# A change to a kernel

A Trainium2 kernel in raw Bass. Each change is traced through the code before it is run; then its result is given, and at the end why.

## The inputs

The reference program's inputs, by name, type and shape:

~~~text
x: float32 [16, 64, 512]
ctx_1024: float32 [16, 1601, 512]
L0_xattn_Wq: float32 [512, 512]
L0_xattn_bq: float32 [512]
L0_xattn_Wkv: float32 [512, 1024]
L0_xattn_bkv: float32 [1024]
L0_xattn_Wout: float32 [512, 512]
L0_xattn_bout: float32 [512]
L0_attn_Wq: float32 [512, 512]
L0_attn_Wk: float32 [512, 512]
L0_attn_Wv: float32 [512, 512]
L0_attn_Wo: float32 [512, 512]
L0_ffn_w1: float32 [8, 2048, 512]
L0_ffn_w2: float32 [8, 512, 1024]
L0_ffn_router_w: float32 [8, 512]
~~~

## The kernel

This version passes the check below. Parts that the changes do not touch are left out, as marked.

~~~python
# ... lines 1 to 4 stand in the diff
F32R = mybir.dt.float32r
U32 = mybir.dt.uint32
I32 = mybir.dt.int32
ALU = mybir.AluOpType
ACT = mybir.ActivationFunctionType
AX = mybir.AxisListType
P = 128
B, LQ, D = 16, 64, 512
# ... lines 13 to 17 left out
NT = B * LQ
TT = NT // P
# ... lines 20 to 26 left out
CHUNK_MAX = CHUNK_W[-1]
TAIL = LC - (JT - 1) * P
E, INTER = 8, 1024
IT = INTER // P
# ... lines 31 to 43 stand in the diff
X_STORES = 16 * (TT + SPARE // P)
ZERO_PIECES = -(-(E * REGION + BLOCK) // (ZERO_ROWS * (B - 1)))
SCRATCH = 4096
WC = 2
# ... lines 48 to 61 left out
LAST_OF_CHUNK = [max(n for n, u in enumerate(UNITS) if u[1] == c) for c in range(CHUNKS)]
# ... lines 63 to 67 left out
START_LAST_OF_CHUNK = [max(n for n, u in enumerate(START) if u[1] == c) for c in range(CHUNKS)]
START_K_WHOLE = [START.index(("K", LAST, p // 2)) for p in range(PAIRS)]
FIRST_SCORES = NU - 3
K_WHOLE = [UNITS.index(("K", CHUNKS - 1, p // 2)) for p in range(PAIRS)]
def pair_of_unit(n):
    return next(p for p in range(PAIRS) if n in sum(AT[p], []))
def positive(value):
    return not isinstance(value, int) or value > 0
def build(nc, x, ctx, wq, bq, wk, wv, bk, bv, wout, bout, lwq, lwk, lwv, lwo, router, w1, w2, out):
    q_parts = nc.dram_tensor("q_parts", (2, D, NT), F32, kind="Internal").ap()
    attn_t = nc.dram_tensor("attn_t", (D, NT), F32, kind="Internal").ap()
    inv_t = nc.dram_tensor("inv_t", (B, PAIRS, 2, LQ), F32, kind="Internal").ap()
    rows_in = nc.dram_tensor("rows_in", ((B - 1) * ZERO_PIECES * ZERO_ROWS, D), F32, kind="Internal").ap()
    slips = nc.dram_tensor("slips", (E * REGION + BLOCK, 2), U32, kind="Internal").ap()
# ... lines 82 to 87 left out
def cross_attention(nc, ident, x, ctx, wq, bq, wk, wv, bk, bv, q_parts, attn_t, inv_t, rows_in):
    with ExitStack() as mem:
        def sb(name, shape, dt=F32):
            return mem.enter_context(nc.sbuf_tensor(name, shape, dt))
# ... lines 92 to 128 left out
        xn_t = v_room[:, 0:DT * NT].rearrange("p (t n) -> p t n", t=DT)
        wk_raw = v_room[:, DT * NT:DT * (NT + D)].rearrange("p (t d) -> p t d", t=DT)
# ... lines 131 to 146 left out
        q_stored = [[sem(f"q_{part}_stored{i}") for i in range(2)] for part in ("hi", "lo")]
# ... lines 148 to 189 left out
        def later(b, par, p, steps):
            if p + steps < PAIRS:
                return b, par, p + steps
            return None if isinstance(b, int) and b == B - 1 else (b + 1, 1 - par, p + steps - PAIRS)
        def splits_at(b, p, kv):
            found = []
            for c in range(CHUNKS):
# ... lines 197 to 199 left out
                if kv and free_at == PAIRS and p == 0 and not (isinstance(b, int) and b == 0):
# ... lines 201 to 203 left out
        def _(sp):
# ... lines 205 to 271 left out
            for n in range(NQ):
# ... lines 273 to 275 left out
                for part, (done, buf) in enumerate(((q_hi_done, q_hi), (q_lo_done, q_lo))):
                    sp.wait_ge(done, n + 1)
                    sp.dma_start(q_parts[part, g * P:(g + 1) * P, half * BANK:(half + 1) * BANK],
                                 buf[n % 2].bitcast(F32)).then_inc(q_stored[part][n % 2], 16)
            for part in range(2):
                for i in range(2):
                    sp.wait_ge(q_stored[part][i], NQ // 2 * 16)
# ... lines 283 to 292 left out
        def _(pool):
            def split_ctx(b, c, ks):
# ... lines 295 to 299 left out
                nc.gpsimd.tensor_tensor(ctx_lo[c % 2][:, 0:w], ctx_raw[c % 2][:, 0:w],
                                        ctx_hi[c % 2][:, 0:w].bitcast(F32), ALU.subtract).then_inc(ctx_lo_done, 1)
# ... lines 302 to 310 left out
            def batch(b, par, kv):
                chunks = CHUNKS * (b + 1) + (2 if isinstance(b, int) and b == 0 else 1)
                for p in range(PAIRS):
# ... lines 314 to 318 left out
                    nc.gpsimd.tensor_tensor(v_parts[:, :, 1, :], v[par][:, :, 64 * p:64 * p + 64],
                                            v_parts[:, :, 0, :].bitcast(F32), ALU.subtract).then_inc(v_lo_done, 1)
# ... lines 321 to 344 left out
        def _(dve):
# ... lines 346 to 364 left out
            def outputs(n, p):
# ... lines 366 to 370 left out
                nc.vector.tensor_tensor(o_mid[:], ps_o[0:64, 0], o_low[:], ALU.add).then_inc(o_step, 1)
                dve.wait_ge(o_step, 2 * n + 2)
                nc.vector.tensor_tensor(o_t[64 * s:64 * s + 64, g, :], ps_o[0:64, 1], o_mid[:], ALU.add).then_inc(o_done, 1)
            def divide(batches):
# ... lines 375 to 378 left out
                nc.vector.tensor_tensor(both, both, rows_inv, ALU.mult).then_inc(o_scaled, 1)
# ... lines 380 to 382 left out
            def guard(n, p):
                q = p % 2
                dve.wait_ge(scores_done, n + 1)
                nc.vector.tensor_reduce(row_max[:, q:q + 1], ps_s[:, S0:S0 + LC], AX.X, ALU.max).then_inc(max_done, 1)
# ... lines 387 to 394 left out
            def rest(n, g, kv):
                m, k, j = rows(TG[g][0]), len(TG[g]), TG[g][0]
                dve.wait_ge(pt_hi_done, n * NG + g + 1)
                nc.vector.tensor_tensor(probs_t[0:m, j:j + k, 1, :], ps_turned[kv][g][0:m, 0:k, :],
                                        probs_t[0:m, j:j + k, 0, :].bitcast(F32), ALU.subtract).then_inc(pt_lo_done, 1)
# ... lines 400 to 428 left out
            def rest_of_values():
                dve.wait_ge(w_hi_done, DT + 1)
                nc.vector.tensor_tensor(wv_lo[:], wv_raw, wv_hi[:].bitcast(F32), ALU.subtract).then_inc(w_lo_done, 1)
            def norm_x():
# ... lines 433 to 438 left out
                nc.vector.tensor_scalar(std[:], mean_var[:, :, 1], LN_EPS, None, ALU.add).then_inc(var_done, 1)
# ... lines 440 to 442 left out
                for t in range(TT):
                    nc.vector.tensor_scalar(xs[:, t, :], xs[:, t, :], mean_var[:, t, 0:1], rstd[:, t:t + 1],
                                            ALU.subtract, ALU.mult).then_inc(xn_done, 1)
            def rest_of_query(n):
# ... lines 447 to 449 left out
                nc.vector.scalar_tensor_tensor(
                    out=q_lo[n % 2], in0=ps_s[:, n % 4 * BANK:(n % 4 + 1) * BANK], scalar=bq_sb[:, n // 2:n // 2 + 1],
                    in1=q_hi[n % 2].bitcast(F32), op0=ALU.add, op1=ALU.subtract).then_inc(q_lo_done, 1)
# ... lines 453 to 455 left out
            nc.vector.tensor_tensor(ctx_lo[0][:, 0:DT * CHUNK_W[0]], ctx_raw[0][:, 0:DT * CHUNK_W[0]],
                                    ctx_hi[0][:, 0:DT * CHUNK_W[0]].bitcast(F32), ALU.subtract).then_inc(ctx_lo_done, 1)
# ... lines 458 to 676 left out
class Tail:
    def __init__(self, nc, mem):
        def sb(name, shape, dt=F32):
            return mem.enter_context(nc.sbuf_tensor(name, shape, dt))
# ... lines 681 to 713 left out
        room("block_room", [(f"kv_blocks{i}", [P, DT, 2, P + DT], F32) for i in range(2)],
             [(f"{n}{i}", [P, BLOCK], F32) for n in ("silu", "y") for i in range(2)])
        room("att_room", [(f"att{i}", [P, D], F32) for i in range(2)] + [(f"att_t{i}", [P, DT, P], F32) for i in range(2)],
             [("down", [P, RB, D], F32)])
# ... lines 718 to 729 left out
def finish_rows(nc, eng, m, r, then, sems):
# ... lines 731 to 733 left out
    nc.vector.tensor_scalar(m.xn[:, r, :], m.x2[:, r, :], m.mean_var[:, r, 0:1], m.rstd[:, r:r + 1],
                            ALU.subtract, ALU.mult).then_inc(xn_done, 1)
def start_rows(nc, eng, m, t, source_ready, then, sems):
# ... lines 737 to 740 left out
    nc.vector.tensor_scalar(m.std[:, t:t + 1], m.mean_var[:, t, 1:2], LN_EPS, None, ALU.add).then_inc(var_done, 1)
SPLIT = ("lwq", "lwk", "lwv")
def output_projection(nc, ident, m, x, attn_t, wout, bout, lwq, lwk, lwv, lwo, router):
    with ExitStack() as stage:
# ... lines 745 to 762 left out
        def _(sp):
            sp.dma_start(wout_sb[:], wout.rearrange("(t p) n -> p t n", p=P)).then_inc(w_loaded["wout"], 16)
            for i in range(4):
                part = slice(i * NT // 4, (i + 1) * NT // 4)
                sp.dma_start(o_t[:, :, part], attn_t.rearrange("(g p) n -> p g n", p=P)[:, :, part]
# ... lines 768 to 793 left out
        def _(pool):
            for i, name in enumerate(SPLIT):
                pool.wait_ge(w_hi_done, i + 1)
                nc.gpsimd.tensor_tensor(m.at[name + "_lo"][:], w_raw[name], m.at[name + "_hi"][:].bitcast(F32),
                                        ALU.subtract).then_inc(w_lo_done, 1)
        @block.vector
        def _(dve):
            steps = [0]
            def then(ins):
                steps[0] += 1
                ins.then_inc(step, 1)
                dve.wait_ge(step, steps[0])
            def add_bias(t):
                dve.wait_ge(x_loaded[t // 2], 16)
                nc.vector.tensor_tensor(xs[:, t, :], xs[:, t, :], m.bout_sb[:], ALU.add).then_inc(x_biased, 1)
            def ready(t):
# ... lines 810 to 813 left out
                nc.vector.tensor_tensor(m.x2[:, t, :], ps[t % 2][:], xs[:, t, :], ALU.add).then_inc(x_added, 1)
# ... lines 815 to 818 left out
            for t in range(TT + 3):
                if t <= TT:
                    norm_rows(nc, dve, m, t, ready, then, norm_sems)
                if t >= 3:
                    r = t - 3
                    dve.wait_ge(xn_hi_done, r + 1)
                    nc.vector.tensor_tensor(xn_lo[:, :, r * P:(r + 1) * P],
                                            ps[2 + r % 2][:].rearrange("p (k c) -> p k c", k=DT),
                                            xn_hi[:, :, r * P:(r + 1) * P].bitcast(F32), ALU.subtract
# ... lines 828 to 849 left out
def attend_route_and_experts(nc, ident, m, rows_in, slips, w1, w2, out):
    with ExitStack() as mem:
        def sb(name, shape, dt=F32):
            return mem.enter_context(nc.sbuf_tensor(name, shape, dt))
# ... lines 854 to 872 left out
        before = sb("before", [P, P], F32R)
        ones = sb("ones", [P, P], F32R)
        region_base = sb("region_base", [P, E])
        limit = sb("limit", [P, E, REGION_BLOCKS])
        slot_no = sb("slot_no", [P, E])
# ... lines 878 to 883 stand in the diff
        last_row = sb("last_row", [P, 1])
        two_pairs = sb("two_pairs", [P, 1])
        pair_from = sb("pair_from", [P, PAIRS_MAX])
# ... lines 887 to 897 left out
        over = sb("over", [P, E, REGION_BLOCKS - 1])
        up_to = sb("up_to", [P, E, E])
        end = sb("end", [P, E])
        past = sb("past", [P, EXTRA, E - 1])
        skip = sb("skip", [P, E - 1])
        slot_f = sb("slot_f", [P, E - 1 + EXTRA])
        row_f = sb("row_f", [P, E - 1 + EXTRA])
        pair_f = sb("pair_f", [P, PAIRS_MAX])
        pairs_f = sb("pairs_f", [P, 1])
        slot_expert = sb("slot_expert", [1, E - 1 + EXTRA], I32)
        slot_row = sb("slot_row", [1, E - 1 + EXTRA], I32)
# ... lines 909 to 911 left out
        counts = sb("counts", [P, E])
# ... lines 913 to 920 left out
        w2_hi, w2_lo, y_hi, y_lo, down = (m.at[n] for n in ("w2_hi", "w2_lo", "y_hi", "y_lo", "down"))
# ... lines 922 to 926 left out
        slot_slips = [sb(f"slot_slips{i}", [P, RB, 2], U32) for i in range(2)]
        ps_pair = [mem.enter_context(nc.psum_tensor(f"ps_pair{i}", [P, 2, BANK], F32)) for i in range(2)]
        ps_one = [mem.enter_context(nc.psum_tensor(f"ps_one{i}", [P, BANK], F32)) for i in range(4)]
        ps_kv, ps_heads = ps_pair
        ps_v, ps_ks, ps_proj, ps_turn = ps_one
        ps_up, ps_d = ps_pair, ps_one[0:RB]
        ps_r = ps_turn[:].rearrange("p (k c) -> p k c", k=DT)
        first_turned = [bank[:].rearrange("p (k c) -> p k c", k=DT) for bank in (ps_v, ps_proj, ps_turn)]
        def turned_rows(s, r):
            return first_turned[r] if isinstance(s, int) and s == 0 else ps_r
# ... lines 937 to 948 left out
        pool_consts, rank_consts = sem("pool_consts"), sem("rank_consts")
# ... lines 950 to 956 left out
        x_stored, added, marked = sem("x_stored"), sem("added"), sem("marked")
# ... lines 958 to 963 left out
        up_done, silu_done, y_done, y_hi_done, y_lo_done = sem("up"), sem("silu"), sem("y"), sem("y_hi"), sem("y_lo")
        parts_done, down_free = sem("down_parts"), sem("down_free")
# ... lines 966 to 973 left out
        def over_slots(engine, slot):
            for k in range(E - 1):
                slot(k, k % 2, False, WIDTH[k])
            engine.wait_ge(tables_done, 5)
            pairs = engine.value_load(slot_pairs[0:1, 0:1], min_val=0, max_val=PAIRS_MAX)
            with engine.Fori(0, PAIRS_MAX) as i:
                with engine.If(i < pairs):
                    slot(i * 2 + E - 1, 1, False, BLOCK)
                    slot(i * 2 + E, 0, False, BLOCK)
            slot(pairs * 2 + E - 1, 1, True, WIDTH[E - 1])
            return pairs * 2 + E - 1
        def is_first(s):
            return isinstance(s, int) and s == 0
        @block.sync
        def _(sp):
            def load_rows(s):
                if positive(s):
                    sp.wait_ge(tables_done, 5)
                    sp.wait_ge(rows_turned, s * RB)
                row = sp.value_load(slot_row[0:1, bass.ds(s, 1)], min_val=0, max_val=E * REGION)
                sp.dma_start(rows[:], rows_in[bass.ds(row, BLOCK), :].rearrange("(r p) d -> p r d", p=P)
                             ).then_inc(rows_loaded, 16)
            def load_slips(s, par):
                if is_first(s):
                    sp.wait_ge(slips_stored, 16 * 2 * TT)
# ... lines 999 to 1005 stand in the diff
                if is_first(s):
                    sp.wait_ge(tables_done, 1)
                e = sp.value_load(slot_expert[0:1, bass.ds(s, 1)], min_val=0, max_val=E - 1)
                for u in range(IT):
# ... lines 1010 to 1018 left out
                    if positive(n - RAW + 1):
                        sp.wait_ge(w1_lo_done, n - RAW + 1)
                    sp.dma_start(w1_raw[u % RAW][:], w1[bass.ds(e, 1), u].rearrange(
# ... lines 1022 to 1026 left out
            for t in range(TT):
                sp.wait_ge(x_added, t + 1)
                sp.dma_start(out[t * P:(t + 1) * P, :], x2[:, t, :]).then_inc(x_stored, 16)
                if t < SPARE // P:
                    sp.dma_start(out[NT + t * P:NT + (t + 1) * P, :], x2[:, t, :]).then_inc(x_stored, 16)
            load_slips(over_slots(sp, slot), 1)
            sp.wait_ge(x_stored, X_STORES)
# ... lines 1034 to 1051 stand in the diff
                    nc.gpsimd.tensor_tensor(w2_lo[:, WC * c:WC * c + WC, :], w2_raw[c % 2][:],
# ... lines 1053 to 1059 stand in the diff
                                         (limit, [[REGION, E], [BLOCK, REGION_BLOCKS]], 0)):
                nc.gpsimd.iota(table[:], pattern=pattern, base=base, channel_multiplier=0,
# ... lines 1062 to 1068 stand in the diff
                pool.wait_ge(placed, r + 1)
                for j in range(2):
                    nc.gpsimd.indirect_dma_start(
                        out=rows_in, out_offset=bass.IndirectOffsetOnAxis(ap=place[:, r, j:j + 1], axis=0),
                        in_=xn[:, r, :], in_offset=None).then_inc(dispatched, 16)
            pool.wait_ge(combine_ready, 1)
            pool.wait_ge(spare_stored, 16)
            for r in range(TT):
                for j in range(2):
                    nc.gpsimd.indirect_dma_start(
# ... lines 1079 to 1086 stand in the diff
                n = IT * s + u
                act.wait_ge(w1_loaded[u % RAW], 16 * (s * (IT // RAW) + u // RAW + 1))
                if positive(n - RAW + 1):
                    act.wait_ge(up_done, n - RAW + 1)
                nc.scalar.copy(w1_hi[u % RAW][:], w1_raw[u % RAW][:]).then_inc(w1_hi_done, 1)
            def load_w2(s, e, c):
                k = NW2 * s + c
                if positive(k - 1):
                    act.wait_ge(w2_lo_done, k - 1)
                act.dma_start(w2_raw[c % 2][:], w2[bass.ds(e, 1), c].rearrange(
                    "a p (k n) -> (a p) k n", k=WC)).then_inc(w2_loaded[c % 2], 16)
            def split_w2(s, c):
                act.wait_ge(w2_loaded[c % 2], 16 * (s * (NW2 // 2) + c // 2 + 1))
                if positive(s):
                    act.wait_ge(parts_done, IT * (s - 1) + WC * (c + 1))
                nc.scalar.copy(w2_hi[:, WC * c:WC * c + WC, :], w2_raw[c % 2][:]).then_inc(w2_hi_done, 1)
            def round_y(s, u, width):
                act.wait_ge(y_done, IT * s + u + 1)
                if positive(s):
                    act.wait_ge(parts_done, IT * (s - 1) + u + 1)
                nc.scalar.copy(y_hi[:, u, 0:width], y[u % 2][:, 0:width]).then_inc(y_hi_done, 1)
            def round_rows(s, par, r):
                act.wait_ge(rows_turned, s * RB + r + 1)
                nc.scalar.copy(rows_hi[par][:, :, r * P:(r + 1) * P], turned_rows(s, r)).then_inc(rows_hi_done, 1)
            def weigh_down(s, par, tiles):
# ... lines 1112 to 1121 stand in the diff
                    n = IT * s + u
                    if u == 0 and not first:
                        round_y(s - 1, IT - 1, WIDTH[s - 1] if isinstance(s, int) else BLOCK)
                    if u + AHEAD < IT:
# ... lines 1126 to 1132 left out
                    if u > 0:
                        round_y(s, u - 1, width)
                    act.wait_ge(up_done, n + 1)
                    if positive(n - 1):
                        act.wait_ge(y_done, n - 1)
                    nc.scalar.activation(silu[u % 2][:, 0:width], ps_up[u % 2][:, 0, 0:width], ACT.Silu).then_inc(silu_done, 1)
                    if u == 0:
                        if first:
                            act.wait_ge(tables_done, 1)
                        e = act.value_load(slot_expert[0:1, bass.ds(s, 1)], min_val=0, max_val=E - 1)
                        load_w2(s, e, 0)
                    if u % WC == WC - 1 and u // WC + 1 < NW2:
                        load_w2(s, e, u // WC + 1)
# ... lines 1146 to 1152 stand in the diff
                    act.wait_ge(mapped, n - 1)
                nc.scalar.activation(expo[n % 2][:], low[n % 2][:], ACT.Exp).then_inc(expo_done, 1)
            act.wait_ge(zero_done, 5)
            for t in range(STEPS):
# ... lines 1157 to 1181 left out
                split_w1(0, u)
            for r in range(RB):
                round_rows(0, 0, r)
# ... lines 1185 to 1191 stand in the diff
            def then(ins):
                steps[0] += 1
                ins.then_inc(step, 1)
                dve.wait_ge(step, steps[0])
            def split_w1(s, u):
                dve.wait_ge(w1_hi_done, IT * s + u + 1)
                nc.vector.tensor_tensor(w1_lo[u % RAW][:], w1_raw[u % RAW][:], w1_hi[u % RAW][:].bitcast(F32),
                                        ALU.subtract).then_inc(w1_lo_done, 1)
            def rest_y(s, u, width):
                dve.wait_ge(y_hi_done, IT * s + u + 1)
                nc.vector.tensor_tensor(y_lo[:, u, 0:width], y[u % 2][:, 0:width], y_hi[:, u, 0:width].bitcast(F32),
                                        ALU.subtract).then_inc(y_lo_done, 1)
            def rest_rows(s, par, r):
                dve.wait_ge(rows_hi_done, s * RB + r + 1)
                nc.vector.tensor_tensor(rows_lo[par][:, :, r * P:(r + 1) * P], turned_rows(s, r),
                                        rows_hi[par][:, :, r * P:(r + 1) * P].bitcast(F32), ALU.subtract
                                        ).then_inc(rows_lo_done, 1)
            def by_lane(row):
                return row.unsqueeze(1).to_broadcast([P, E, E])
            def by_row(column):
                return column.unsqueeze(2).to_broadcast([P, E, E])
            def slot_tables():
                dve.wait_ge(totalled, 1)
                then(nc.vector.tensor_copy(counts[:], TOTALS))
                then(nc.vector.tensor_tensor(key[:], counts[:], region_base[:], ALU.subtract))
                then(nc.vector.scalar_tensor_tensor(out=key[:], in0=key[:], scalar=float(E), in1=lane[:],
# ... lines 1218 to 1231 stand in the diff
                then(nc.vector.tensor_reduce(end[:], up_to[:], AX.X, ALU.add))
                then(nc.vector.tensor_scalar(pair_f[:], pair_from[:], end[:, E - 1:E], None, ALU.is_lt))
                then(nc.vector.tensor_reduce(pairs_f[:], pair_f[:], AX.X, ALU.add))
                nc.vector.tensor_copy(slot_pairs[:], pairs_f[0:1, :]).then_inc(tables_done, 1)
                then(nc.vector.tensor_scalar(two_pairs[:], pairs_f[:], 2.0, None, ALU.mult))
                some = slot_no[:, 0:EXTRA]
                then(nc.vector.tensor_tensor(past[:], some.unsqueeze(2).to_broadcast([P, EXTRA, E - 1]),
                                             end[:, 0:E - 1].unsqueeze(1).to_broadcast([P, EXTRA, E - 1]), ALU.is_ge))
                then(nc.vector.tensor_reduce(slot_f[:, E - 1:], past[:], AX.X, ALU.add))
                then(nc.vector.tensor_scalar(is_last[:], some, two_pairs[:, 0:1], None, ALU.is_equal))
                last = sorted_f[:, E - 1:E]
                then(nc.vector.tensor_scalar(to_last[:], slot_f[:, E - 1:], -1.0, last, ALU.mult, ALU.add))
                then(nc.vector.tensor_tensor(to_last[:], to_last[:], is_last[:], ALU.mult))
# ... lines 1245 to 1255 stand in the diff
                then(nc.vector.tensor_scalar(last_row[:], last, float(REGION), None, ALU.mult))
                then(nc.vector.tensor_scalar(to_last[:], extra_row, -1.0, last_row[:, 0:1], ALU.mult, ALU.add))
                then(nc.vector.tensor_tensor(to_last[:], to_last[:], is_last[:], ALU.mult))
                then(nc.vector.tensor_tensor(extra_row, extra_row, to_last[:], ALU.add))
                nc.vector.tensor_copy(slot_row[:, E - 1:], row_f[0:1, E - 1:]).then_inc(tables_done, 1)
            def combine_weights():
                dve.wait_ge(exp_done, 1)
                then(nc.vector.tensor_reduce(total[:], lifted[:, :, 0:E], AX.X, ALU.add))
                then(nc.vector.reciprocal(total[:], total[:]))
                nc.vector.tensor_tensor(slip[:, :, :, 1].bitcast(F32), lifted[:, :, E:E + 2],
                                        total[:].unsqueeze(2).to_broadcast([P, TT, 2]), ALU.mult).then_inc(combine_ready, 1)
            def slot(s, par, last, width):
                for u in range(IT):
                    if u == 0 and not is_first(s):
                        rest_y(s - 1, IT - 1, WIDTH[s - 1] if isinstance(s, int) else BLOCK)
# ... lines 1271 to 1274 left out
                    if u > 0:
                        rest_y(s, u - 1, width)
                    dve.wait_ge(silu_done, IT * s + u + 1)
                    nc.vector.tensor_tensor(y[u % 2][:, 0:width], ps_up[u % 2][:, 1, 0:width], silu[u % 2][:, 0:width], ALU.mult
                                            ).then_inc(y_done, 1)
                    if TURN_ROWS < u <= TURN_ROWS + RB and not last:
# ... lines 1281 to 1292 left out
            for n in range(NF + 1):
# ... lines 1294 to 1297 left out
                    nc.vector.tensor_scalar(low[n % 2][:], ps_map[n % 4], 0.0, None, ALU.min).then_inc(low_done, 1)
                if n >= 1:
                    r = n - 1
# ... lines 1301 to 1307 stand in the diff
            then(nc.vector.tensor_scalar(spare_at[:], spare_at[:], SPARE - 1, NT, ALU.bitwise_and, ALU.bitwise_or))
            nc.vector.memset(spare[:, :, 1], 0).then_inc(spare_made, 1)
            nc.vector.tensor_copy(spare[:, :, 0], spare_at[:]).then_inc(spare_made, 1)
            nc.vector.tensor_scalar(taken_before[:, 0, :], lane[:], float(REGION // P), None, ALU.mult).then_inc(counted, 1)
            def ready(t):
                dve.wait_ge(proj_done, t + 1)
                nc.vector.tensor_tensor(x2[:, t, :], ps_proj[:], x2[:, t, :], ALU.add).then_inc(x_added, 1)
                dve.wait_ge(x_added, t + 1)
            def choose(r):
# ... lines 1317 to 1322 left out
                then(nc.vector.tensor_tensor(picked[:, r], lane[:].unsqueeze(1).to_broadcast([P, 2, E]),
                                             top_f[:, r, :].unsqueeze(2).to_broadcast([P, 2, E]), ALU.is_equal))
                nc.vector.tensor_tensor(chosen[:, r, :], picked[:, r, 0], picked[:, r, 1], ALU.add).then_inc(chosen_done, 1)
                dve.wait_ge(chosen_done, r + 1)
                dve.wait_ge(counted, r + 1)
                nc.vector.tensor_tensor(taken_before[:, r + 1, :], taken_before[:, r, :].bitcast(F32),
                                        chosen[:, r, :].bitcast(F32), ALU.add).then_inc(counted, 1)
            def assign(r):
                dve.wait_ge(ranked, r + 1)
                nc.vector.tensor_tensor(at[:, r], RANKS.unsqueeze(1).to_broadcast([P, 2, E]), picked[:, r], ALU.mult
                                        ).then_inc(ranks_read, 1)
                dve.wait_ge(ranks_read, r + 1)
                then(nc.vector.tensor_reduce(place_f[:, r, :], at[:, r], AX.X, ALU.add))
                nc.vector.tensor_copy(place[:, r, :], place_f[:, r, :]).then_inc(placed, 1)
            dve.wait_ge(consts_done, 1)
            for t in range(STEPS):
# ... lines 1339 to 1345 left out
                if 0 <= r < TT:
# ... lines 1347 to 1349 left out
                    for i in range(2):
                        nc.vector.tensor_tensor(
                            kv_blocks[r % 2][:, 2 * i:2 * i + 2, :, 0:P].rearrange("p g b c -> p (g b) c"), kv_of[i],
                            same_head[:].unsqueeze(1).to_broadcast([P, DT, P]), ALU.mult)
                    nc.vector.tensor_tensor(
                        kv_blocks[r % 2][:, :, :, P:].rearrange("p g b c -> p (g b) c"),
                        head_of[:].unsqueeze(1).to_broadcast([P, 2 * DT, DT]),
                        KEY_SUMS.unsqueeze(2).to_broadcast([P, 2 * DT, DT]), ALU.mult).then_inc(blocks_done, 1)
                r = t - HEADS
                if 0 <= r < TT:
                    dve.wait_ge(heads_done, r + 1)
                    then(nc.vector.tensor_scalar(den[r % 2][:], heads[:, :, :, P:], LIN_EPS, None, ALU.add))
# ... lines 1362 to 1364 left out
                    for i in range(2):
                        last = nc.vector.tensor_tensor(
                            att[r % 2][:, i * 2 * P:(i + 1) * 2 * P].rearrange("p (g h c) -> p g h c", g=2, h=DT),
                            heads[:, i, :, 0:P].rearrange("p g (h c) -> p g h c", h=DT),
                            den[r % 2][:, i].unsqueeze(3).to_broadcast([P, 2, DT, HD]), ALU.mult)
# ... lines 1370 to 1377 left out
            for into, source in ((lifted[:, :, 0:E], logits[:]), (lifted[:, :, E:E + 2], top[:, :, 0:2])):
                nc.vector.tensor_tensor(into, source, top[:, :, 0:1].to_broadcast([P, TT, into.shape[2]]), ALU.subtract
# ... lines 1380 to 1384 left out
            for r in range(RB):
                rest_rows(0, 0, r)
            end_slot = over_slots(dve, slot)
            rest_y(end_slot, IT - 1, WIDTH[-1])
        @block.tensor
        def _(pe):
            def product(to, still, moving):
                for k in range(DT):
                    for i, (a, b) in enumerate(((0, 0), (0, 1), (1, 0))):
                        last = nc.tensor.matmul(to, still[a][:, k, :], moving[b][:, k, :],
                                                start=(k == 0 and i == 0), stop=(k == DT - 1 and i == 2))
                return last
            def turn_rows(s, r):
                if r == 0:
                    pe.wait_ge(rows_loaded, 16 * (s + 1))
                if positive(RB * s + r) and not is_first(s):
                    pe.wait_ge(rows_lo_done, RB * s + r)
# ... lines 1402 to 1404 left out
            def up(s, par, u, width):
                n = IT * s + u
                pe.wait_ge(w1_lo_done, n + 1)
                if u == 0:
                    pe.wait_ge(rows_lo_done, RB * (s + 1))
                if positive(n - 1):
                    pe.wait_ge(y_done, n - 1)
                for side in range(2):
                    for k in range(DT):
                        hi, lo = w1_hi[u % RAW][:, k, side, :], w1_lo[u % RAW][:, k, side, :]
                        for i, (still, moving) in enumerate([(hi, rows_hi[par]), (hi, rows_lo[par]), (lo, rows_hi[par])]):
                            last = nc.tensor.matmul(ps_up[u % 2][:, side, 0:width], still, moving[:, k, 0:width],
                                                    start=(k == 0 and i == 0), stop=(k == DT - 1 and i == 2))
                last.then_inc(up_done, 1)
            def down_part(s, k, tiles):
# ... lines 1420 to 1430 stand in the diff
                r = t - ROUTE
                pe.wait_ge(xnt_done, r + 1)
                pe.wait_ge(blocks_done, sums)
# ... lines 1434 to 1439 left out
            def rank(t):
# ... lines 1441 to 1449 left out
            def slot(s, par, last, width):
                for u in range(IT):
                    up(s, par, u, width)
# ... lines 1453 to 1459 stand in the diff
                if n >= 4:
                    pe.wait_ge(mapped, n - 3)
                if n < TT:
                    dims, part = slice(n // 2 * P, (n // 2 + 1) * P), slice(n % 2 * BANK, (n % 2 + 1) * BANK)
                    last = product(ps_map[n % 4], (w_hi["lwq"][:, :, dims], w_lo["lwq"][:, :, dims]),
                                   (xn_hi[:, :, part], xn_lo[:, :, part]))
                else:
                    part = slice((n - TT) * P, (n - TT + 1) * P)
                    last = product(ps_map[n % 4], (xn_hi[:, :, part], xn_lo[:, :, part]), (w_hi["lwk"], w_lo["lwk"]))
                last.then_inc(made, 1)
            for t in range(STEPS):
                if t < TT:
                    if t >= 1:
                        pe.wait_ge(v_copied, 2 * t)
                    part = slice(t * P, (t + 1) * P)
                    product(ps_v[:], (xn_hi[:, :, part], xn_lo[:, :, part]), (w_hi["lwv"], w_lo["lwv"])
# ... lines 1476 to 1511 left out
                if ROUTE <= t < TT:
                    rank(t)
# ... lines 1514 to 1524 left out
                if t > TT:
                    rank(t - 1)
# ... lines 1527 to 1547 left out
            pe.wait_ge(counted, TT + 1)
            pe.wait_ge(ranks_read, TT)
            nc.tensor.matmul(TOTALS, ones[:], taken_before[:, TT, :], start=True, stop=True).then_inc(totalled, 1)
            for r in range(RB):
# ... lines 1552 to 1558 stand in the diff
    import numpy as np
    import concourse.bacc as bacc
    from concourse.bass_utils import run_bass_kernel_spmd
# ... lines 1562 to 1565 left out
    ctx = np.concatenate([ctx[:, :, :, c * CW:c * CW + CHUNK_W[c]].transpose(0, 2, 1, 3).reshape(B + 1, P, -1)
                          for c in range(CHUNKS)], axis=2)
# ... lines 1568 to 1571 left out
    arrays = {
        "x": np.asarray(x).reshape(NT, D),
# ... lines 1574 to 1585 left out
    args.append(nc.dram_tensor(_OUT, (NT + SPARE, D), F32, kind="ExternalOutput").ap())
# ... lines 1587 to 1589 left out
    return r.results[0][_OUT][:NT].reshape(B, LQ, D)
~~~

## The check

Each version is built for the chip and then run in the instruction-level simulator with its race detector on. The run must end, and the outputs must be finite and agree with the reference within bounds. A version can fail by a data race, a semaphore race, a deadlock, NaN or inf, wrong values, a read of memory that it has not written, or a refusal by the build. The simulator fills memory that was never written with NaN and refuses most reads of bytes that still belong to an earlier tile. The race detector takes semaphore waits and drains, with what follows from them, as order. Queue order serves between TensorE's matmuls and transposes, except in the row-tile case below; on another engine it does not order a compute instruction's write after an earlier compute instruction's read, whatever the distance. It also counts as data races, when nothing orders them, two engines on one PSUM bank and 32-partition quadrant, reads included; two matmuls from different row tiles of one tiling mode into one bank and quadrant; and two Pool instructions in which different Q7 cores both read or both write the same 16 partitions, the cores being counted from each operand's start partition. A wait on an engine's compute instruction covers its earlier compute instructions. Most reads of SBUF or PSUM bytes last written under another tensor's name are refused, padding included.

## Change 1, to the kernel above

~~~diff
--- before.py
+++ after.py
@@ -1,4 +1,5 @@
 from contextlib import ExitStack
+from itertools import product as combinations
 import concourse.bass as bass
 from concourse import mybir
 F32 = mybir.dt.float32
@@ -31,13 +32,29 @@
 BANK = 512
 BLOCK = 384
 RB = BLOCK // P
-WIDTH = [min(BLOCK, -(-(2 * NT // (k + 1)) // 2) * 2) for k in range(E)]
-LAST_RB = -(-WIDTH[-1] // P)
-PAIRS_MAX = (2 * NT // (BLOCK + 1) + 1) // 2
-EXTRA = 2 * PAIRS_MAX + 1
+WIDTH = [320, 320, 288, 288, 256, 192, BLOCK, 128]
+RANK_OF_SLOT = [1, 2, 3, 4, 5, 6, 0, 7]
+def most_extra():
+    by_rank = [WIDTH[RANK_OF_SLOT.index(rank)] for rank in range(E)]
+    most = 0
+    for extra in combinations(range(REGION_BLOCKS), repeat=E):
+        least = [by_rank[rank] + BLOCK * (n - 1) + 1 if n else 0 for rank, n in enumerate(extra)]
+        if sum(max(least[rank:]) for rank in range(E)) <= 2 * NT and max(least) <= NT:
+            most = max(most, sum(extra))
+    return most
+def tile_rows(s):
+    width = WIDTH[s] if isinstance(s, int) else BLOCK
+    return [min(P, width - r * P) for r in range(-(-width // P))]
+def tiles_before(s):
+    if isinstance(s, int):
+        return sum(len(tile_rows(k)) for k in range(s))
+    return s * RB - sum(RB - len(tile_rows(k)) for k in range(E - 1))
+LAST_TILES = tile_rows(E - 1)
 ZERO_W = 256
 ZERO_ROWS = P * ZERO_W // D
 REGION_BLOCKS = -(-NT // BLOCK)
+PAIRS_MAX = (most_extra() + 1) // 2
+EXTRA = 2 * PAIRS_MAX + 1
 REGION = REGION_BLOCKS * BLOCK
 SLIPS = (E * REGION + BLOCK) // P
 SPARE = 512
@@ -878,6 +895,10 @@
         rank_of = sb("rank_of", [P, E])
         key = sb("key", [P, E])
         pairwise = sb("pairwise", [P, E, E])
+        lead = sb("lead", [P, E])
+        width_row = sb("width_row", [P, E])
+        width_of = sb("width_of", [P, E])
+        beyond = sb("beyond", [P, E])
         sorted_f = sb("sorted_f", [P, E])
         is_last = sb("is_last", [P, EXTRA])
         to_last = sb("to_last", [P, EXTRA])
@@ -999,7 +1020,7 @@
                     sp.wait_ge(tables_done, 5)
                 row = sp.value_load(slot_row[0:1, bass.ds(s, 1)], min_val=0, max_val=E * REGION)
                 if positive(s - 1):
-                    sp.wait_ge(added, 16 * RB * (s - 1))
+                    sp.wait_ge(added, tiles_before(s - 1) * 16)
                 sp.dma_start(slot_slips[par][:], slips[bass.ds(row, BLOCK), :].rearrange("(r p) c -> p r c", p=P)
                              ).then_inc(slips_loaded, 16)
             def slot(s, par, last, width):
@@ -1034,18 +1055,18 @@
         @block.gpsimd
         def _(pool):
             def add_rows(s, par, tiles):
-                pool.wait_ge(down_free, RB * s + tiles)
+                pool.wait_ge(down_free, tiles_before(s) + len(tiles))
                 if is_first(s):
                     pool.wait_ge(x_stored, X_STORES)
                 else:
-                    pool.wait_ge(added, 16 * RB * s)
+                    pool.wait_ge(added, tiles_before(s) * 16)
                 if positive(s):
                     pool.wait_ge(marked, s)
                 nc.gpsimd.tensor_tensor(added_mark[:], ident[:, 0:1], ident[:, 1:2], ALU.subtract).then_inc(marked, 1)
-                for r in range(tiles):
+                for r, m in enumerate(tiles):
                     nc.gpsimd.indirect_dma_start(
-                        out=out, out_offset=bass.IndirectOffsetOnAxis(ap=slot_slips[par][:, r, 0:1], axis=0),
-                        in_=down[:, r, :], in_offset=None, compute_op=ALU.add).then_inc(added, 16)
+                        out=out, out_offset=bass.IndirectOffsetOnAxis(ap=slot_slips[par][0:m, r, 0:1], axis=0),
+                        in_=down[0:m, r, :], in_offset=None, compute_op=ALU.add).then_inc(added, 16)
             def slot(s, par, last, width):
                 for c in range(NW2):
                     pool.wait_ge(w2_hi_done, NW2 * s + c + 1)
@@ -1053,7 +1074,7 @@
                                             w2_hi[:, WC * c:WC * c + WC, :].bitcast(F32), ALU.subtract
                                             ).then_inc(w2_lo_done, 1)
                 if not is_first(s):
-                    add_rows(s - 1, 1 - par, RB)
+                    add_rows(s - 1, 1 - par, tile_rows(s - 1))
             nc.gpsimd.memset(all_ones[:], 1.0).then_inc(pool_consts, 1)
             for table, pattern, base in ((lane, [[1, E]], 0), (slot_no, [[1, E]], 0),
                                          (pair_from, [[2, PAIRS_MAX]], 0), (region_base, [[REGION, E]], 0),
@@ -1062,7 +1083,9 @@
                                allow_small_or_imprecise_dtypes=True).then_inc(pool_consts, 1)
             nc.gpsimd.iota(spare_at[:], pattern=[[1, SLIPS]], base=0, channel_multiplier=SLIPS).then_inc(pool_consts, 1)
             nc.gpsimd.iota(token[:], pattern=[[P, TT], [0, 2]], base=0, channel_multiplier=1).then_inc(pool_consts, 1)
-            pool.wait_ge(pool_consts, 8)
+            for k in range(E):
+                nc.gpsimd.memset(width_row[:, k:k + 1], float(WIDTH[k])).then_inc(pool_consts, 1)
+            pool.wait_ge(pool_consts, 8 + E)
             nc.gpsimd.affine_select(out=triangle[:], in_=all_ones[:], compare_op=ALU.is_gt, fill=0.0, base=0,
                                     pattern=[[1, P]], channel_multiplier=-1).then_inc(pool_consts, 1)
             for r in range(TT):
@@ -1079,8 +1102,8 @@
                         out=slips, out_offset=bass.IndirectOffsetOnAxis(ap=place[:, r, j:j + 1], axis=0),
                         in_=slip[:, r, j, :], in_offset=None).then_inc(slips_stored, 16)
             last = over_slots(pool, slot)
-            add_rows(last, 1, LAST_RB)
-            pool.wait_ge(added, 16 * (RB * last + LAST_RB))
+            add_rows(last, 1, LAST_TILES)
+            pool.wait_ge(added, (tiles_before(last) + len(LAST_TILES)) * 16)
         @block.scalar
         def _(act):
             def split_w1(s, u):
@@ -1112,10 +1135,10 @@
                 act.wait_ge(parts_done, IT * (s + 1))
                 act.wait_ge(slips_loaded, 16 * (s + 1))
                 if positive(s):
-                    act.wait_ge(added, 16 * RB * s)
-                for r in range(tiles):
-                    nc.scalar.activation(down[:, r, :], ps_d[r][:], ACT.Copy, scale=slot_slips[par][:, r, 1:2].bitcast(F32)
-                                         ).then_inc(down_free, 1)
+                    act.wait_ge(added, tiles_before(s) * 16)
+                for r, m in enumerate(tiles):
+                    nc.scalar.activation(down[0:m, r, :], ps_d[r][0:m, :], ACT.Copy,
+                                         scale=slot_slips[par][0:m, r, 1:2].bitcast(F32)).then_inc(down_free, 1)
             def slot(s, par, last, width):
                 first = is_first(s)
                 for u in range(IT):
@@ -1146,7 +1169,7 @@
                     if TURN_ROWS < u <= TURN_ROWS + RB and not last:
                         round_rows(s + 1, 1 - par, u - TURN_ROWS - 1)
                 if not first:
-                    weigh_down(s - 1, 1 - par, RB)
+                    weigh_down(s - 1, 1 - par, tile_rows(s - 1))
             for n in range(NF):
                 act.wait_ge(low_done, n + 1)
                 if n >= 2:
@@ -1185,7 +1208,7 @@
             end_slot = over_slots(act, slot)
             round_y(end_slot, IT - 1, WIDTH[-1])
             split_w2(end_slot, NW2 - 1)
-            weigh_down(end_slot, 1, LAST_RB)
+            weigh_down(end_slot, 1, LAST_TILES)
         @block.vector
         def _(dve):
             steps = [0]
@@ -1218,14 +1241,23 @@
                                                     op0=ALU.mult, op1=ALU.subtract))
                 then(nc.vector.tensor_tensor(pairwise[:], by_lane(key[:]), by_row(key[:]), ALU.is_gt))
                 then(nc.vector.tensor_reduce(rank_of[:], pairwise[:], AX.X, ALU.add))
+                then(nc.vector.tensor_scalar(lead[:], rank_of[:], 0.0, float(E - 1), ALU.is_equal, ALU.mult))
+                then(nc.vector.scalar_tensor_tensor(out=lead[:], in0=rank_of[:], scalar=-1.0, in1=lead[:],
+                                                    op0=ALU.add, op1=ALU.add))
+                then(nc.vector.tensor_scalar(beyond[:], rank_of[:], float(E - 1), None, ALU.is_equal))
+                then(nc.vector.tensor_tensor(rank_of[:], lead[:], beyond[:], ALU.add))
                 then(nc.vector.tensor_tensor(pairwise[:], by_lane(rank_of[:]), by_row(slot_no[:]), ALU.is_equal))
                 then(nc.vector.tensor_tensor(pairwise[:], pairwise[:], by_lane(lane[:]), ALU.mult))
                 then(nc.vector.tensor_reduce(sorted_f[:], pairwise[:], AX.X, ALU.add))
                 nc.vector.tensor_copy(slot_expert[:, 0:E - 1], sorted_f[0:1, 0:E - 1]).then_inc(tables_done, 1)
                 then(nc.vector.tensor_scalar(row_f[:, 0:E - 1], sorted_f[:, 0:E - 1], float(REGION), None, ALU.mult))
                 nc.vector.tensor_copy(slot_row[:, 0:E - 1], row_f[0:1, 0:E - 1]).then_inc(tables_done, 1)
-                then(nc.vector.tensor_tensor(over[:], counts[:].unsqueeze(2).to_broadcast([P, E, REGION_BLOCKS - 1]),
-                                             limit[:, :, 1:], ALU.is_gt))
+                then(nc.vector.tensor_tensor(pairwise[:], by_row(rank_of[:]), by_lane(slot_no[:]), ALU.is_equal))
+                then(nc.vector.tensor_tensor(pairwise[:], pairwise[:], by_lane(width_row[:]), ALU.mult))
+                then(nc.vector.tensor_reduce(width_of[:], pairwise[:], AX.X, ALU.add))
+                then(nc.vector.tensor_tensor(beyond[:], counts[:], width_of[:], ALU.subtract))
+                then(nc.vector.tensor_tensor(over[:], beyond[:].unsqueeze(2).to_broadcast([P, E, REGION_BLOCKS - 1]),
+                                             limit[:, :, 0:REGION_BLOCKS - 1], ALU.is_gt))
                 then(nc.vector.tensor_reduce(blocks[:], over[:], AX.X, ALU.add))
                 then(nc.vector.tensor_tensor(up_to[:], by_row(lane[:]), by_lane(lane[:]), ALU.is_ge))
                 then(nc.vector.tensor_tensor(up_to[:], up_to[:], by_lane(blocks[:]), ALU.mult))
@@ -1245,11 +1277,13 @@
                 then(nc.vector.tensor_tensor(slot_f[:, E - 1:], slot_f[:, E - 1:], to_last[:], ALU.add))
                 nc.vector.tensor_copy(slot_expert[:, E - 1:], slot_f[0:1, E - 1:]).then_inc(tables_done, 1)
                 then(nc.vector.tensor_scalar(skip[:], blocks[:, 0:E - 1], -float(BLOCK), float(REGION), ALU.mult, ALU.add))
+                then(nc.vector.tensor_tensor(skip[:], skip[:], width_of[:, 1:E], ALU.add))
+                then(nc.vector.tensor_tensor(skip[:], skip[:], width_of[:, 0:E - 1], ALU.subtract))
                 then(nc.vector.tensor_tensor(past[:], past[:], skip[:].unsqueeze(1).to_broadcast([P, EXTRA, E - 1]),
                                              ALU.mult))
                 extra_row = row_f[:, E - 1:]
                 then(nc.vector.tensor_reduce(extra_row, past[:], AX.X, ALU.add))
-                then(nc.vector.tensor_scalar(extra_row, extra_row, float(BLOCK), None, ALU.add))
+                then(nc.vector.tensor_scalar(extra_row, extra_row, width_of[:, 0:1], None, ALU.add))
                 then(nc.vector.scalar_tensor_tensor(out=extra_row, in0=some, scalar=float(BLOCK), in1=extra_row,
                                                     op0=ALU.mult, op1=ALU.add))
                 then(nc.vector.tensor_scalar(extra_row, extra_row, float(E * REGION), None, ALU.min))
@@ -1301,7 +1335,7 @@
                     dve.wait_ge(expo_done, r + 1)
                     nc.vector.scalar_tensor_tensor(out=mapped_to(r), in0=ps_map[r % 4], scalar=0.0,
                                                    in1=expo[r % 2][:], op0=ALU.max, op1=ALU.add).then_inc(mapped, 1)
-            dve.wait_ge(pool_consts, 9)
+            dve.wait_ge(pool_consts, 9 + E)
             nc.vector.tensor_copy(before[:], triangle[:]).then_inc(rank_consts, 1)
             nc.vector.tensor_copy(ones[:], all_ones[:]).then_inc(rank_consts, 1)
             nc.vector.tensor_copy(slip[:, :, :, 0], token[:])
@@ -1420,11 +1454,11 @@
                 pe.wait_ge(y_lo_done, IT * s + k + 1)
                 pe.wait_ge(w2_lo_done, NW2 * s + k // WC + 1)
                 if k == 0 and positive(s):
-                    pe.wait_ge(down_free, RB * s)
-                for r in range(tiles):
-                    yh, yl = (part[:, k, r * P:(r + 1) * P] for part in (y_hi, y_lo))
+                    pe.wait_ge(down_free, tiles_before(s))
+                for r, m in enumerate(tiles):
+                    yh, yl = (part[:, k, r * P:r * P + m] for part in (y_hi, y_lo))
                     for i, (still, moving) in enumerate([(yh, w2_hi), (yh, w2_lo), (yl, w2_hi)]):
-                        last = nc.tensor.matmul(ps_d[r][:], still, moving[:, k, :], start=(k == 0 and i == 0),
+                        last = nc.tensor.matmul(ps_d[r][0:m, :], still, moving[:, k, :], start=(k == 0 and i == 0),
                                                 stop=(k == IT - 1 and i == 2))
                 last.then_inc(parts_done, 1)
             def route(t, sums):
@@ -1453,7 +1487,7 @@
                     if not is_first(s):
                         if u == 0 and isinstance(s, int) and s == 1:
                             pe.wait_ge(tables_done, 1)
-                        down_part(s - 1, u, RB)
+                        down_part(s - 1, u, tile_rows(s - 1))
                     if TURN_ROWS <= u < TURN_ROWS + RB and not last:
                         turn_rows(s + 1, u - TURN_ROWS)
             for n in range(NF):
@@ -1552,7 +1586,7 @@
                 turn_rows(0, r)
             end_slot = over_slots(pe, slot)
             for k in range(IT):
-                down_part(end_slot, k, LAST_RB)
+                down_part(end_slot, k, LAST_TILES)
 _OUT = "out_dram"
 def kernel(x, ctx_1024, L0_xattn_Wq, L0_xattn_bq, L0_xattn_Wkv, L0_xattn_bkv, L0_xattn_Wout, L0_xattn_bout,
            L0_attn_Wq, L0_attn_Wk, L0_attn_Wv, L0_attn_Wo, L0_ffn_w1, L0_ffn_w2, L0_ffn_router_w):
~~~

### Trace

1. The diff, hunk by hunk.
 - Imports `itertools.product` as `combinations`.
 - Constants: `WIDTH` = 320, 320, 288, 288, 256, 192, 384, 128; adds `RANK_OF_SLOT`, `most_extra`, `tile_rows`, `tiles_before`, `LAST_TILES`; recomputes `PAIRS_MAX` and `EXTRA`.
 - SBUF: `lead`, `width_row`, `width_of`, `beyond`, each [P, 8] fp32.
 - SP `load_slips`: wait on `added` becomes `tiles_before(s - 1) * 16`; buffer `slot_slips[par]`.
 - Pool `add_rows`: per-tile row counts; waits on `down_free` and `added`; eight memsets, `pool_consts` 8 + E.
 - ACT `weigh_down`: trimmed `down` and `ps_d`, wait on `added`.
 - DVE `slot_tables`: new slot order, overflow counts and extra rows; `pool_consts` wait 9 + E.
 - PE `down_part`: trimmed outputs, wait on `down_free`.

2. Constants. `most_extra()` is called after `REGION_BLOCKS` = 3. Widths by rank are 384, 320, 320, 288, 288, 256, 192, 128. One extra each for ranks 1 to 6 needs 3*321 + 2*289 + 257 + 193 = 1991, which fits in 2048. Adding rank 0 gives 2055 and adding rank 7 gives 2120, both too many. Two extras for rank 0 plus ranks 1 to 4 need 1989, again 6 extras. So `most` = 6, `PAIRS_MAX` = 3, `EXTRA` = 7, and `slot_no[:, 0:EXTRA]` stays inside 8. The new tables add 128 bytes per partition.

3. Slot order. `lead` = 7*(rank == 0), then rank - 1 + lead, then +1 for rank 7. Rank 0 gives 6, rank 1 gives 0, rank 6 gives 5, rank 7 gives 7, which agrees with `RANK_OF_SLOT`. Each step goes through `then`, so DVE read-after-write is held by a semaphore.

4. Overflow. Does `counts` carry the region base while `limit` does not? `limit` has pattern `[[REGION, E], [BLOCK, REGION_BLOCKS]]`, so `limit[e, b]` = 1152e + 384b, and `taken_before` starts from `lane * REGION // P`, so both carry it. `beyond > limit[:, :, 0:2]` tests n - width > 0 and > 384. Rank 1 with 1024 rows needs 704 beyond its width, two blocks. This closes.

5. Extra rows. The sum of `skip` over earlier experts is REGION*e - BLOCK*end[e-1] + width[e] - width[0]. Adding `width_of[:, 0:1]` and BLOCK*x gives REGION*e + width[e] + BLOCK*(x - end[e-1]). A second extra for width 384 ends at 1152, inside its region. An odd total pads with rows beyond expert 7's count. The clamp at 9216 plus 384 rows fits 9600.

6. Pool constants. `all_ones`, five tables, `spare_at` and `token` make 8; eight memsets make 16 = 8 + E; `affine_select` makes 17 = 9 + E. DVE waits for 17 before any read of `width_row`. The memsets write separate columns from the same core mapping.

7. Trimmed tiles. Counts per static slot are 3, 3, 3, 3, 2, 2, 3. The third tile of slot 0 has 64 rows: PE reads `y_hi[:, k, 256:320]`, writes `ps_d[2][0:64, :]`, ACT copies 64 partitions, Pool scatters the same 64. All operands start at partition 0 and no unwritten row is read. The first dynamic slot handles `s - 1` = 6 as an expression and uses `BLOCK`, which is `WIDTH[6]`, so `round_y` and `rest_y` agree too. The final slot uses one 128-row tile.

8. Counts for dynamic slots. `tiles_before` of an expression is 3s - sum(3 - len) over seven static slots = 3s - 2. At s = 7 this is 19 and 3+3+3+3+2+2+3 = 19. At s = 6 it is 16 and the true sum is 16. `weigh_down(6)`, `add_rows(6)` and `down_part(6)` use s = 6, so `down_free` goes to 19 and `added` to 16*16. These close.

9. Does any wait use an expression below 6? `load_slips(s)` calls `tiles_before(s - 1)`. The call after the loop, `load_slips(over_slots(sp, slot), 1)`, loads the last slot's slips after `slot(last)` has run, so `slot(s)` loads those of s - 1. The call inside `slot` is in a part left out, but this final call fits only that form. In the first dynamic slot s = 2i + 7, so `load_slips(2i + 6)` asks `tiles_before(2i + 5)`. At i = 0 the expression gives 3*5 - 2 = 13; the true number through slot 4 is 3+3+3+3+2 = 14. With no pairs, the final slot meets the same expression. The wait is 208 instead of 224.

10. What does 208 leave open? Slot 6 has par 0, so its load overwrites `slot_slips[0]`, last used by slot 4. Pool's `add_rows(4)` waits for `added` >= 192, then issues two indirect DMAs, each reading offsets from `slot_slips[0]` and each adding 16. Both are in flight together. The Trainium skill (DMA: Bandwidth & Descriptors) states that engines finish independently, that two in-flight DMAs sharing one semaphore can fill each other's count, and that queue placement does not order completion. So 208 can be met by a mixture of the two transfers. It proves neither of them finished, and the second may still read offsets that the SP load replaces.

11. Is SP already behind 224 by another path? `added` >= 224 is awaited by ACT in `weigh_down(5)` at the end of its slot 6, and by Pool in `add_rows(5)` at the end of its slot 6. SP's slot 7 waits on `w1_lo_done` >= n - RAW + 1. That chain reaches ACT's slot 7 only when unit 56 + u - RAW was split there, at u of at least RAW + AHEAD. `rows_turned` reaches back only to PE's slot 6, where `down_free` 14 speaks of copies and not of adds. RAW, AHEAD and the unit at which slips are loaded are left out. A load in an early or middle unit is uncovered; one after the last unit could be covered.

12. Other places. The final call `load_slips(2*pairs + 7)` uses 6 or more and is exact. Static slots use integer sums; slot 6 calls `load_slips(5)` with 12, exact. `tables_done` still reaches 5, and the last Pool wait adds one tile to 3s - 2.

13. Weighing. The tables, widths and trimmed operands hold. The one fault is the slips wait at the static-to-dynamic boundary: 13 tiles for 14, on a semaphore with two increments of 16 in flight. The wait is met before the overwrite, so a semaphore race comes first and the data race on `slot_slips[0]` second. The forecast is a semaphore race, with some chance of a pass if a hidden position of the load orders SP behind ACT's slot 7.

Verdict before the run: it fails with a semaphore race (chance of passing: 36 in 100).

### Result

The version failed with a semaphore race.

~~~text
SemaphoreRace: SP (I-16465) waits for semaphore $225 t_added >= 208, which can be met by Pool (I-9059) (incremented it to 208) and also by Pool (I-9062) (incremented it to 224): on hardware the wait may pass after either.
~~~

## Trying a fix

Step 9 found it: SP's 208 is `3*5 - 2`, while slots 0 to 4 give 224, so I-9059 or I-9062 can meet it. Ascending widths put both two-tile slots first; `tiles_before` then holds at 5 for every symbolic caller, unlike a patch to one wait.

~~~diff
--- before.py
+++ after.py
@@ -33,6 +33,6 @@
 BLOCK = 384
 RB = BLOCK // P
-WIDTH = [320, 320, 288, 288, 256, 192, BLOCK, 128]
-RANK_OF_SLOT = [1, 2, 3, 4, 5, 6, 0, 7]
+WIDTH = [192, 256, 288, 288, 320, 320, BLOCK, 128]
+RANK_OF_SLOT = [6, 5, 4, 3, 2, 1, 0, 7]
 def most_extra():
     by_rank = [WIDTH[RANK_OF_SLOT.index(rank)] for rank in range(E)]
@@ -1242,8 +1242,6 @@
                 then(nc.vector.tensor_tensor(pairwise[:], by_lane(key[:]), by_row(key[:]), ALU.is_gt))
                 then(nc.vector.tensor_reduce(rank_of[:], pairwise[:], AX.X, ALU.add))
-                then(nc.vector.tensor_scalar(lead[:], rank_of[:], 0.0, float(E - 1), ALU.is_equal, ALU.mult))
-                then(nc.vector.scalar_tensor_tensor(out=lead[:], in0=rank_of[:], scalar=-1.0, in1=lead[:],
-                                                    op0=ALU.add, op1=ALU.add))
-                then(nc.vector.tensor_scalar(beyond[:], rank_of[:], float(E - 1), None, ALU.is_equal))
+                then(nc.vector.tensor_scalar(lead[:], rank_of[:], -1.0, float(E - 2), ALU.mult, ALU.add))
+                then(nc.vector.tensor_scalar(beyond[:], rank_of[:], float(E - 1), float(E), ALU.is_equal, ALU.mult))
                 then(nc.vector.tensor_tensor(rank_of[:], lead[:], beyond[:], ALU.add))
                 then(nc.vector.tensor_tensor(pairwise[:], by_lane(rank_of[:]), by_row(slot_no[:]), ALU.is_equal))
~~~

Slots 0 to 4 now hold 2, 2, 3, 3, 3 tiles, so 13 and 208 are exact, with 16 and 19 following. Slot 5's scatters start only after Pool has waited for `tiles_before(5)`. Ranks 0 to 6 map to 6 minus rank, and rank 7 to 7. Widths by rank, `PAIRS_MAX` and slot 6 stay unchanged. The risk is a left-out line tied to slot 0's width, or a fault hidden behind this race; a pass is likely. Chance of passing: 82 in 100.

The patched version passed the check.

The run confirms the boundary count: with ascending widths 13 tiles is the true total, so the patch cures the fault and adds no order. The new order and the shorter rank formula passed only together, and not on a chip. What is given up is the change's order of falling widths in slots 0 to 5. `tiles_before` still holds at 5 only while no static slot from 5 on is short; a guard belongs there.

## Why change 1 failed

For a wait for at least a count, an increment that could meet it in place of one that the wait counted is safe only if it is ordered after the wait or after the increments that the wait counted. The increment that brings `added` to 224 is ordered after neither: `add_rows(4)` issues its two DMAs with no wait between them, and nothing holds the second back until SP's wait for 208 has passed. Before the change every slot before the last added RB tiles, so `16 * RB * (s - 1)` ended on a slot boundary. On a chip the wait can pass early too: the Trainium skill (DMA: Bandwidth & Descriptors) states that two DMAs in flight on one semaphore can fill each other's count.

The trace in hindsight. Step 9 decided it, and step 10 named the two adds in flight. Step 9 inferred the call inside `slot`, which stands in left-out lines, from the final call; the reported count supports it. Step 11 left open whether another path orders SP behind the full count; the result settles that none does, since the detector found the wait ambiguous. The second fault of step 13, a data race on `slot_slips[0]`, was not reported; in the patched version the wait that precedes that load covers every tile of slots 0 to 4.

To carry over. When slots stop having equal tile counts and a closed form replaces a running sum for runtime indices, evaluate every wait that uses it at each index it can meet, the smallest first, including `s - 1`. Compare each value with the true sum at a slot boundary.
